# A change to a kernel

A Trainium2 kernel in raw Bass. Each change is traced through the code before it is run; then its result is given, and at the end why.

## The inputs

The reference program's inputs, by name, type and shape:

~~~text
x: float32 [32, 64, 256]
cond_64: float32 [32, 64]
mask_BxS_bf1: bool [32, 64]
L0_cond_g_norm: float32 [256]
L0_cond_Wq: float32 [256, 1024]
L0_cond_Wkv: float32 [256, 128]
L0_cond_q_scale: float32 [64]
L0_cond_k_scale: float32 [64]
L0_cond_null_attn_bias: float32 [16]
L0_cond_w0: float32 [1, 256]
L0_cond_b0: float32 [256]
L0_cond_g0: float32 [256]
L0_cond_w1: float32 [256, 256]
L0_cond_b1: float32 [256]
L0_cond_g1: float32 [256]
L0_cond_w2: float32 [256, 16]
L0_cond_b2: float32 [16]
L0_cond_Wout: float32 [1024, 256]
L0_cond_g_out: float32 [256]
L0_attn_Wq: float32 [256, 256]
L0_attn_Wk: float32 [256, 256]
L0_attn_Wv: float32 [256, 256]
L0_attn_Wo: float32 [256, 256]
L0_attn_decay_logit: float32 []
L0_attn_out_scale: float32 []
L0_cond2_wt: float32 [8, 256]
L0_cond2_wg: float32 [8, 64]
L0_cond2_w_gate: float32 [8, 256, 128]
L0_cond2_w_up: float32 [8, 256, 128]
L0_cond2_w_down: float32 [8, 128, 256]
L0_cond2_sw_gate: float32 [256, 256]
L0_cond2_sw_up: float32 [256, 256]
L0_cond2_sw_down: float32 [256, 256]
L0_ffn_W1: float32 [256, 1024]
L0_ffn_b1: float32 [1024]
L0_ffn_W2: float32 [1024, 256]
L0_ffn_b2: float32 [256]
~~~

## The kernel

This version passes the check below. Parts that the changes do not touch are left out, as marked.

~~~python
import concourse.bass as bass
from concourse import mybir
from contextlib import ExitStack
F32 = mybir.dt.float32
F32R = mybir.dt.float32r
U32 = mybir.dt.uint32
I32 = mybir.dt.int32
U8 = mybir.dt.uint8
ALU = mybir.AluOpType
ACT = mybir.ActivationFunctionType
AX_X = mybir.AxisListType.X
P = 128
B, S, D = (32, 64, 256)
T = B * S
NT = T // P
KD = D // P
H, DH = (16, 64)
HP = H // 2
NK = S + 1
QKV = H * DH + 2 * DH
NB3 = 3
QB = QKV // NB3
QH = QB // DH
PB = QH // 2
E, M = (8, 128)
# ... lines 26 to 31 left out
TG = GT // P
SB = GT // S
BATCHES = ((0, 8), (8, 8))
# ... lines 35 to 44 left out
BANK = 512
LATE = FB + E + B + KD * E
def adaln_attention_ffn(nc, a, out):
    ctx = ExitStack()
    with ctx:
        def sb(name, shape, dt=F32, scope=ctx):
            return scope.enter_context(nc.sbuf_tensor(name, shape, dt))
        xs = sb('xs', [P, NT, D])
        ident = sb('ident', [P, P])
# ... lines 54 to 87 left out
        with ExitStack() as first:
            def s1(name, shape, dt=F32):
                return sb(name, shape, dt, first)
# ... lines 91 to 93 left out
            wout_h = s1('wout_h', [P, HP, D], F32R)
            wout_l = s1('wout_l', [P, HP, D], F32R)
# ... lines 96 to 100 left out
            bias = s1('bias', [P, H, NK])
            biasm = s1('biasm', [P, H, NK])
            mneg = s1('mneg', [P, NT, NK])
            decay = s1('decay', [P, P])
            colsc = s1('colsc', [P, 32])
            half = s1('half', [P, H + 1])
# ... lines 107 to 112 left out
            xn = s1('xn', [P, D])
            xnT_h = s1('xnT_h', [P, KD, P], F32R)
            xnT_l = s1('xnT_l', [P, KD, P], F32R)
            sq = s1('sq', [P, H + 1, DH])
            ss = s1('ss', [P, H + 1])
            sc = s1('sc', [P, H + 1])
            rn = s1('rn', [P, H + 1])
# ... lines 120 to 127 stand in the diff
            mx = s1('mx', [P, H])
            pe = s1('pe', [P, H, NK])
            den = s1('den', [P, H])
            rden = s1('rden', [P, H])
            pr = s1('pr', [P, H * S])
# ... lines 133 to 139 left out
            with ExitStack() as early2:
# ... lines 141 to 146 left out
                w2p = s2('w2p', [P, KD, H])
                relT = s2('relT', [H, 2 * DH])
                goutr = s2('goutr', [P, D])
                nulls = s2('nulls', [P, 2 * DH + H])
                nkB, nullb, nvr = nulls[:, 0:DH], nulls[:, DH:DH + H], nulls[0:2, DH + H:2 * DH + H]
                nksq = s2('nksq', [P, DH])
                mask_u = s2('mask_u', [P, NT, S], U8)
                zeros = s2('zeros', [P, 2, 2, P])
            pT_h = s1('pT_h', [P, HP, P], F32R)
            pT_l = s1('pT_l', [P, HP, P], F32R)
            oT_h = s1('oT_h', [P, HP, P], F32R)
            oT_l = s1('oT_l', [P, HP, P], F32R)
# ... lines 159 to 180 left out
        with ExitStack() as routing:
            lg = sb('lg', [P, NT, E], scope=routing)
            score = sb('score', [P, NT, E], scope=routing)
# ... lines 184 to 215 left out
        bank = [ctx.enter_context(nc.psum_tensor(f'bank{i}', [P, BANK], F32)) for i in range(8)]
        xdram = nc.dram_tensor('slot_x', (ROWS, D), F32, kind='Internal')
        ydram = nc.dram_tensor('slot_y', (SLOTS * P, D), F32, kind='Internal')
        rel_dram = nc.dram_tensor('rel_scratch', (H, S, S), F32, kind='Internal')
        sems = {}
        for n in '''ld_x0 ld_x1 ld_x2 ld_rows ld_qkv ld_q2 ld_out ld_att ld_mlp ld_cols ld_mask ld_late st_rel ld_bias ld_u ld_f st_out
                    pc vc p_const p_tables p_ln    v_zero v_null  v_ln v_hn
                    v_rawqkv v_lower v_fold   v_decay  v_lin
# ... lines 224 to 230 stand in the diff
                    ohs rank_t pos tab st_zero st_x ld_xq0 ld_xq1 ld_xq2 ld_xq3 st_y0 st_y1 ld_g0 ld_g1 ld_g2 ld_g3
                    bx_t bxh bxl bgu_t bg ba bh bht_t bhh bhl bdn_t by
                    gate_t up_t gs lk hw hh hl down_t p ym yv yT_t yT_h yT_l f1_t fr fh fl f2_t obuf'''.split():
            sems[n] = ctx.enter_context(nc.semaphore('s_' + n))
        counted = {}
        def upto(name):
            counted[name] = counted.get(name, 0) + 1
            return counted[name]
        def due(count):
            return max(count, 0) if isinstance(count, int) else count
        def settle(e):
            e.memset(carrier[:, :], 0.0)
        GN, GO, KSC, QSC, DLG, OSC, NKC, NVC, G0, G1, B2C, NSS, NRN, KQS, LNV, LNR, GOS, NKK, NX, MXN, ABX, EXA, LNA, LND, EX1 = (0, 2, 4, 5, 6, 7, 8, 9, 10, 12, 14, 15, 16, 17, 18, 19, 20, 22, 23, 24, 25, 26, 27, 28, 29)
# ... lines 244 to 250 stand in the diff
        SPLIT0 = 0
        def at_step(mapping, i):
            if isinstance(i, int) and i in mapping:
                mapping[i]()
        def pipeline(e, body, after={}):
            def edge(i):
                body(i, i % 2, lambda off: 0 <= i + off < NT, divmod(i - SPLIT0, 2) if i >= SPLIT0 else None)
                at_step(after, i)
# ... lines 259 to 265 left out
        def batch_of(g):
            return [b for b, (t0, n) in enumerate(BATCHES) if t0 <= g * TG < t0 + n][0]
        def batch_bank(b):
            return bank[1 if b % 2 == 0 else 0]
        def x_parts(g, k):
            h, l = (x1A_h, x1A_l) if g < 2 else (x1B_h, x1B_l)
            at_g = slice(g % 2 * GT, (g % 2 + 1) * GT)
# ... lines 273 to 281 left out
        def split_passes(e, dst, stat, mov, start, stop, **kw):
            e.matmul(dst, stat[0], mov[0], start=start, stop=False, **kw)
            e.matmul(dst, stat[0], mov[1], start=False, stop=False, **kw)
# ... lines 285 to 292 left out
        def _(e):
# ... lines 294 to 299 left out
            e.dma_start(colsc[:, 0:B2C + 1], a['cols']).then_inc(sems['ld_cols'], 16)
            e.dma_start(nulls[:, :], a['nulls'].to_broadcast([P, 2 * DH + H])).then_inc(sems['ld_cols'], 16)
            e.dma_start(raw_qkv[:, :, H * DH:QKV], kp('c_Wkv')).then_inc(sems['ld_qkv'], 16)
            e.dma_start(raw_qkv[:, :, 2 * QB:H * DH], kp('c_Wq')[:, :, 2 * QB:H * DH]).then_inc(sems['ld_qkv'], 16)
            e.dma_start(raw_qkv[:, :, 0:2 * QB], kp('c_Wq')[:, :, 0:2 * QB]).then_inc(sems['ld_q2'], 16)
# ... lines 305 to 315 left out
            for b in range(2):
                e.dma_start(bias[b * S:(b + 1) * S, :, 0:S], rel_dram.ap().rearrange('h i j -> i h j')).then_inc(sems['ld_bias'], 16)
# ... lines 318 to 335 left out
            with e.Fori(0, ZPARTS) as x:
                e.wait_ge(sems['unit'], due(x + NS))
                load_unit(gate_e, up_e, down_e, bass.ds(x, 1))
                e.dma_start(zero_v[bass.ds(x, 1), :, :, :].rearrange('c p q d -> p (c q) d'), zrow[:, :].rearrange('p (o d) -> p o d', o=1).to_broadcast([P, ROWS // P // ZPARTS, D])).then_inc(sems['st_zero'], 16)
# ... lines 340 to 374 left out
        def _(e):
            def diagonal(t, pattern, base, cm):
                return e.affine_select(out=t, in_=t, compare_op=ALU.not_equal, fill=1.0, base=base, pattern=pattern, channel_multiplier=cm)
            e.memset(half[:, :], -0.5).then_inc(sems['pc'], 1)
            e.wait_ge(sems['pc'], upto('pc'))
            e.memset(posrow[:, :], 1.0).then_inc(sems['pc'], 1)
            e.wait_ge(sems['pc'], upto('pc'))
            e.iota(posrow[0:1, 0:DH], pattern=[[-1, DH]], base=S - 1, channel_multiplier=0, allow_small_or_imprecise_dtypes=True).then_inc(sems['pc'], 1)
            e.wait_ge(sems['pc'], upto('pc'))
            e.memset(ident[:, :], 0.0).then_inc(sems['pc'], 1)
            e.wait_ge(sems['pc'], upto('pc'))
            diagonal(ident[:, :], [[-1, P]], 0, 1).then_inc(sems['pc'], 1)
            e.wait_ge(sems['pc'], upto('pc'))
            def position_norm(n):
                e.wait_ge(sems['v_ln'], due(n + 1))
                e.tensor_tensor(col(LNR, DH), col(LNV, DH), half[0:DH, 0:1], ALU.pow).then_inc(sems['p_ln'], 1)
                e.wait_ge(sems['p_ln'], upto('p_ln'))
            def constants():
                e.memset(zeros[:, :, :, :], 0.0).then_inc(sems['pc'], 1)
                e.wait_ge(sems['pc'], upto('pc'))
                before = mneg[:, 0:2, 0:S]
                e.memset(before, 1.0).then_inc(sems['pc'], 1)
                e.wait_ge(sems['pc'], upto('pc'))
                e.tensor_copy(ones[:, :].rearrange('p (a b) -> p a b', b=S), before).then_inc(sems['pc'], 1)
                e.wait_ge(sems['pc'], upto('pc'))
                e.affine_select(out=before, in_=before, compare_op=ALU.is_gt, fill=0.0, base=0, pattern=[[S, 2], [1, S]], channel_multiplier=-1).then_inc(sems['pc'], 1)
# ... lines 401 to 408 stand in the diff
                e.wait_ge(sems['pc'], upto('pc'))
            def late_constants():
                e.wait_ge(sems['ld_mask'], 16 * 1)
                e.tensor_scalar(mneg[:, :, 0:S], mask_u[:, :, :], -1.0, BIG, ALU.add, ALU.mult).then_inc(sems['pc'], 1)
                e.wait_ge(sems['pc'], upto('pc'))
                e.memset(zrow[:, :], 0.0).then_inc(sems['pc'], 1)
                e.wait_ge(sems['pc'], upto('pc'))
                e.memset(cg[:, :, :, :], 0.0).then_inc(sems['pc'], 1)
                e.wait_ge(sems['pc'], upto('pc'))
                e.memset(pair_of[:, :], 0.0).then_inc(sems['pc'], 1)
                e.wait_ge(sems['pc'], upto('pc'))
                diagonal(pair_of[:, :].rearrange('p (a b) -> p a b', b=S), [[-1, 2], [0, S]], 0, 1).then_inc(sems['pc'], 1)
                e.wait_ge(sems['pc'], upto('pc'))
                e.iota(iota_j[:, :], pattern=[[1, SLOTS]], base=0, channel_multiplier=0, allow_small_or_imprecise_dtypes=True).then_inc(sems['pc'], 1)
                e.wait_ge(sems['pc'], upto('pc'))
                for n in range(WORD):
                    e.memset(powers[:, :].rearrange('p (w n) -> p w n', n=WORD)[:, :, n:n + 1], float(E ** n)).then_inc(sems['pc'], 1)
                    e.wait_ge(sems['pc'], upto('pc'))
                for b in range(NB):
                    e.memset(rmask[b][:, :, :], 1.0).then_inc(sems['pc'], 1)
                    e.wait_ge(sems['pc'], upto('pc'))
                    e.memset(rmask[b][:, :, 0:1], 0.0).then_inc(sems['pc'], 1)
                    e.wait_ge(sems['pc'], upto('pc'))
                e.iota(decay[:, :], pattern=[[-1, P]], base=-1, channel_multiplier=1, allow_small_or_imprecise_dtypes=True).then_inc(sems['pc'], 1)
                e.wait_ge(sems['pc'], upto('pc'))
                e.iota(iota_e[:, :], pattern=[[1, E]], base=0, channel_multiplier=0, allow_small_or_imprecise_dtypes=True).then_inc(sems['p_const'], 1)
                e.wait_ge(sems['p_const'], upto('p_const'))
            def after_norm0():
                constants()
                position_norm(1)
                e.wait_ge(sems['v_null'], 1)
                e.tensor_tensor(col(NRN), col(NSS), half[:, 0:1], ALU.pow).then_inc(sems['p_tables'], 1)
# ... lines 441 to 453 stand in the diff
            def first_bias():
                e.wait_ge(sems['ld_bias'], 16 * 2)
                mask_bias(0)
            after_keys = {0: first_bias}
            def after_first_scores():
# ... lines 459 to 461 left out
                e.wait_ge(sems['v_rawqkv'], due(NB3))
            def mask_decay():
                e.wait_ge(sems['a_decay'], 3)
                e.affine_select(out=decay[:, :], in_=decay[:, :], compare_op=ALU.is_gt, fill=0.0, base=0, pattern=[[-1, P]], channel_multiplier=1).then_inc(sems['pc'], 1)
                e.wait_ge(sems['pc'], upto('pc'))
                e.memset(decay[S:P, 0:S], 0.0).then_inc(sems['p_tables'], 1)
                e.wait_ge(sems['p_tables'], upto('p_tables'))
            def after_second_scores():
                e.wait_ge(sems['v_lower'], 1)
            def mask_bias(i):
                e.wait_ge(sems['sim'], due(NB3 * i))
                e.tensor_tensor(biasm[:, :, :], bias[:, :, :], (mneg[:, i:i + 1, :] if isinstance(i, int) else mneg[:, bass.ds(i, 1), :]).to_broadcast([P, H, NK]), ALU.add).then_inc(sems['biasm'], 1)
            def split_unit(u):
                e.wait_ge(sems['unit_h'], due(u + 1))
                e.tensor_tensor(at_tile(wu_l, u), stage[:, :], at_tile(wu_h, u).bitcast(F32), ALU.subtract).then_inc(sems['unit'], 1)
# ... lines 477 to 494 stand in the diff
                    e.wait_ge(sems['pT_t'], due(2 * (i - 1)))
                    e.tensor_tensor(pr[:, :].rearrange('p (h k) -> p h k', h=H), pe[:, :, 0:S], rden[:, :].rearrange('p (h o) -> p h o', o=1).to_broadcast([P, H, S]), ALU.mult).then_inc(sems['pr'], 1)
# ... lines 497 to 502 left out
                if live(0):
                    e.wait_ge(sems['mx'], due(i + 1))
                    e.tensor_tensor(sim[:, :, :], sim[:, :, :], mx[:, :].rearrange('p (h o) -> p h o', o=1).to_broadcast([P, H, NK]), ALU.subtract).then_inc(sems['simc'], 1)
# ... lines 506 to 512 stand in the diff
                    e.wait_ge(sems['xn'], due(i + 2))
                    e.tensor_tensor(rs1[:, :], ve1[:, :], half[:, 0:1], ALU.pow).then_inc(sems['ln1_rs'], 1)
# ... lines 515 to 518 left out
            for b, (t0, n) in enumerate(BATCHES):
# ... lines 520 to 539 left out
        def _(e):
# ... lines 541 to 550 left out
            def qkv_upper(c):
                for k in range(KD):
                    last = e.activation(wqkv_h[:, k, c * QB:(c + 1) * QB], raw_qkv[:, k, c * QB:(c + 1) * QB], ACT.Copy, scale=col(GN + k))
# ... lines 554 to 562 left out
            def wout_upper():
                e.wait_ge(sems['ld_out'], 16 * 1)
                e.activation(wout_h[:, :, :], raw_out[:, :, :], ACT.Copy).then_inc(sems['a_wouth'], 1)
                e.wait_ge(sems['a_wouth'], upto('a_wouth'))
            def wvo_upper():
                e.wait_ge(sems['v_fold'], 2 + KD)
                e.activation(wvo_h[:, :, :], wvo_f[:, :, :], ACT.Copy).then_inc(sems['a_tables'], 1)
                e.wait_ge(sems['a_tables'], upto('a_tables'))
            before_squares = {-1: before_first_squares, 0: wvo_upper, NT: lambda: x_upper(1)}
            def decay_exp():
                e.wait_ge(sems['v_decay'], 1)
                e.activation(col(EXA), col(ABX), ACT.Exp, scale=-1.0).then_inc(sems['a_decay'], 1)
                e.wait_ge(sems['a_decay'], upto('a_decay'))
            def decay_log():
                e.wait_ge(sems['v_decay'], 2)
                e.activation(col(LNA), col(EX1), ACT.Ln).then_inc(sems['a_decay'], 1)
                e.wait_ge(sems['a_decay'], upto('a_decay'))
            def decay_power():
                e.wait_ge(sems['v_decay'], 3)
                e.activation(decay[:, :], decay[:, :], ACT.Exp, scale=col(LND)).then_inc(sems['a_decay'], 1)
                e.wait_ge(sems['a_decay'], upto('a_decay'))
            def wt_upper():
                e.wait_ge(sems['ld_late'], 16 * 2)
                e.activation(wt_h[:, :, :], wt_raw[:, :, :], ACT.Copy).then_inc(sems['a_tables'], 1)
# ... lines 587 to 593 stand in the diff
                if live(1):
                    e.wait_ge(sems['xnT'], due(i + 2))
                    e.wait_ge(sems['qkv'], due(NB3 * (i + 1)))
                    e.activation(xnT_h[:, :, :], bank[0][:, 0:D].rearrange('p (k t) -> p k t', k=KD), ACT.Copy).then_inc(sems['xnT_h'], 1)
                if live(-3):
                    e.wait_ge(sems['rt_t'], due(i - 2))
                    e.wait_ge(sems['vo_t'], due(i - 3))
                    e.activation(rT_h[:, :, :], bank[7][:, 0:D].rearrange('p (k t) -> p k t', k=KD), ACT.Copy).then_inc(sems['rT_h'], 1)
                if live(-1):
                    e.wait_ge(sems['av_t'], due(2 * (i - 1)))
                    for c in range(2):
                        e.wait_ge(sems['pT_t'], due(2 * (i - 1) + c + 1))
                        e.activation(pT_h[:, 4 * c:4 * c + 4, :], bank[4 + c][:, :].rearrange('p (b t) -> p b t', b=4), ACT.Copy).then_inc(sems['pT_h'], 1)
                def z_copy():
                    e.wait_ge(sems['znT_t'], due(i - 1))
                    e.wait_ge(sems['sc_t'], due(i - 2))
# ... lines 610 to 616 stand in the diff
                        e.activation(sq[:, QH * c:QH * c + n, :], bank[1 + c][:, 0:n * DH].rearrange('p (h d) -> p h d', d=DH), ACT.Square).then_inc(sems['sq'], 1)
                        if m == 1 and live(-2):
                            z_copy()
                elif live(-2):
                    z_copy()
                if live(-1):
                    e.wait_ge(sems['wo_t'], due(i - 1))
                    for b in range(2):
                        e.wait_ge(sems['av_t'], due(2 * (i - 1) + b + 1))
                        e.activation(oT_h[:, :, b * S:(b + 1) * S], bank[6 + b][:, :].rearrange('p (c t) -> p c t', c=HP), ACT.Identity, bias=col(NVC)).then_inc(sems['oT_h'], 1)
                if live(0):
                    e.wait_ge(sems['simc'], due(i + 1))
                    e.wait_ge(sems['pr'], due(i))
                    e.activation(pe[:, :, :], sim[:, :, :], ACT.Exp).then_inc(sems['pe'], 1)
                if live(1):
                    e.wait_ge(sems['av_t'], due(2 * i))
                    e.wait_ge(sems['qkv'], due(NB3 * (i + 2)))
# ... lines 634 to 639 stand in the diff
                if part is not None and part[1] == 0:
                    u = part[0]
                    e.wait_ge(sems['ld_u'], 48 * (u + 1))
                    e.activation(at_tile(wu_h, u), stage[:, :], ACT.Copy).then_inc(sems['unit_h'], 1)
            def split_dense(c):
                e.wait_ge(sems['ld_f'], 16 * (2 if c < KD else 4))
                dst = w1_h[:, c, :] if c < KD else w2_h[:, (c - KD) * 4:(c - KD) * 4 + 4, :].rearrange('p k n -> p (k n)')
                e.activation(dst, fstage[:, c % 2, :], ACT.Copy).then_inc(sems['f_h'], 1)
            def x_upper(g):
                for k in range(KD):
                    e.wait_ge(sems['x1T_t'], due(KD * g + k + 1))
                    e.activation(x_parts(g, k)[0], bank[2 + k][:, :], ACT.Copy).then_inc(sems['x1T_h'], 1)
            def router_exp(b):
                t0, n = BATCHES[b]
                e.wait_ge(sems['lgs'], due(b + 1))
                e.activation(le[:, t0:t0 + n, :], lg[:, t0:t0 + n, :], ACT.Exp, scale=0.5).then_inc(sems['ra'], 1)
            def first_x():
                e.wait_ge(sems['lg_t'], 1)
                e.activation(cg[:, :, 0, :], bank[1][0:2, 0:NT * E].rearrange('p (t e) -> p t e', e=E), ACT.Copy).then_inc(sems['cg'], 1)
# ... lines 659 to 661 left out
            def unit_gate(n):
                e.wait_ge(sems['gate_t'], due(n + 1))
                e.wait_ge(sems['lk'], due(n))
                e.activation(gs[:, :], gate_bank(n)[:, :], ACT.Copy, scale=0.01).then_inc(sems['gs'], 1)
            def unit_upper(n):
# ... lines 667 to 669 left out
                e.activation(hh[:, n % 2, :], hw[:, n % 2, :], ACT.Copy).then_inc(sems['hh'], 1)
            def shared_out(g):
                e.wait_ge(sems['down_t'], due(NS * (g + 1)))
                for c in range(2):
                    e.activation(p_all[:, g * TG + 2 * c:g * TG + 2 * c + 2, :], bank[2 + c][:, :].rearrange('p (t n) -> p t n', t=2), ACT.Copy).then_inc(sems['p'], 1)
# ... lines 675 to 691 left out
            def slot_x(s):
                e.wait_ge(sems['bx_t'], due(s + 1))
                e.wait_ge(sems['bgu_t'], due(s - 1))
                e.activation(bxT_h[:, s % 2, :, :, :].rearrange('p t k m -> p (t k m)'), bank[s % 2][:, :], ACT.Copy).then_inc(sems['bxh'], 1)
            def slot_leak(s):
                e.wait_ge(sems['bgu_t'], due(s + 1))
                e.wait_ge(sems['ba'], due(s))
                e.activation(bg[:, :, :], bank[2 + s % 2][:, :].rearrange('p (t h m) -> p t h m', t=2, h=2)[:, :, 0, :], ACT.Copy, scale=0.01).then_inc(sems['bg'], 1)
            def slot_h(s):
                e.wait_ge(sems['bht_t'], due(s + 1))
                e.wait_ge(sems['bdn_t'], due(s - 1))
                e.activation(bhT_h[:, s % 2, :, :], bank[4 + s % 2][:, 0:2 * P].rearrange('p (t m) -> p t m', t=2), ACT.Copy).then_inc(sems['bhh'], 1)
            def slot_y(s):
                e.wait_ge(sems['bdn_t'], due(s + 1))
                e.wait_ge(sems[f'st_y{s % 2}'], 16 * (s // 2))
                e.activation(yb[:, s % 2, :, :], bank[6 + s % 2][:, :].rearrange('p (t n) -> p t n', t=2), ACT.Copy).then_inc(sems['by'], 1)
            e.activation(b2hl[:, :], b2r[:, :], ACT.Copy).then_inc(sems['b2_h'], 1)
# ... lines 709 to 726 left out
            def y_upper(g):
                for k in range(KD):
                    e.wait_ge(sems['yT_t'], due(KD * g + k + 1))
                    e.wait_ge(sems['f1_t'], due(FB * g))
                    e.activation(yT_h[:, k, :], bank[k][:, :], ACT.Copy).then_inc(sems['yT_h'], 1)
# ... lines 732 to 746 left out
        def _(e):
            e.wait_ge(sems['pc'], 5)
# ... lines 749 to 768 left out
            def after_first_stats():
                e.wait_ge(sems['ld_cols'], 16 * 2)
                e.tensor_scalar(col(KQS), col(KSC), col(QSC), 8.0, ALU.mult, ALU.mult).then_inc(sems['vc'], 1)
                e.wait_ge(sems['vc'], upto('vc'))
                e.tensor_scalar(col(NX), col(DLG), -1.0, None, ALU.mult).then_inc(sems['vc'], 1)
                e.wait_ge(sems['vc'], upto('vc'))
                e.tensor_tensor(col(ABX), col(NX), col(DLG), ALU.max).then_inc(sems['v_decay'], 1)
                e.wait_ge(sems['v_decay'], upto('v_decay'))
                position_scale(0)
            def after_first_xn():
# ... lines 779 to 782 left out
                e.tensor_scalar(nvhl[:, :], nvhl[:, :].bitcast(F32), ident[0:2, 0:1], None, ALU.mult).then_inc(sems['vc'], 1)
                e.wait_ge(sems['vc'], upto('vc'))
                e.scalar_tensor_tensor(nvhl[:, :], nvf[:, :], ident[0:2, 1:2], nvhl[:, :].bitcast(F32), ALU.mult, ALU.add).then_inc(sems['vc'], 1)
# ... lines 786 to 788 left out
                e.reduce_sum(col(NSS), nksq[:, :], AX_X).then_inc(sems['vc'], 1)
                e.wait_ge(sems['vc'], upto('vc'))
                e.tensor_scalar(col(NSS), col(NSS), 1e-24, None, ALU.max).then_inc(sems['v_null'], 1)
                e.wait_ge(sems['v_null'], upto('v_null'))
                e.wait_ge(sems['pc'], 6)
# ... lines 794 to 803 left out
            def bias_table():
                e.wait_ge(sems['t_mlp'], 3)
                e.tensor_scalar(relT[:, 0:DH], bank[7][0:H, 0:DH], col(B2C, H), None, ALU.add).then_inc(sems['v_lin'], 1)
                e.wait_ge(sems['v_lin'], upto('v_lin'))
                e.wait_ge(sems['p_tables'], 1)
                e.tensor_scalar(col(NKK), col(NKC), col(NRN), col(KQS), ALU.mult, ALU.mult).then_inc(sems['v_null'], 1)
                e.wait_ge(sems['v_null'], upto('v_null'))
            before_second_sums = {-1: bias_table}
            def fold_qk():
# ... lines 813 to 816 left out
                for k in range(KD):
                    e.scalar_tensor_tensor(mqk[:, k, :], bank[7][:, k * D:(k + 1) * D], col(GO + k), goutr[:, :], ALU.mult, ALU.mult).then_inc(sems['v_fold'], 1)
                    e.wait_ge(sems['v_fold'], upto('v_fold'))
            def decay_rate():
# ... lines 821 to 823 left out
                e.tensor_scalar(col(MXN), col(NX), 0.0, None, ALU.max).then_inc(sems['vc'], 1)
                e.wait_ge(sems['vc'], upto('vc'))
                e.wait_ge(sems['a_decay'], 2)
                e.tensor_tensor(col(LND), col(LNA), col(MXN), ALU.add).then_inc(sems['vc'], 1)
                e.wait_ge(sems['vc'], upto('vc'))
                e.tensor_scalar(col(LND), col(LND), -1.0, None, ALU.mult).then_inc(sems['v_decay'], 1)
# ... lines 830 to 834 left out
            def decay_sum():
                e.wait_ge(sems['a_decay'], 1)
                e.tensor_scalar(col(EX1), col(EXA), 1.0, None, ALU.add).then_inc(sems['v_decay'], 1)
                e.wait_ge(sems['v_decay'], upto('v_decay'))
            def decay_ready():
                e.wait_ge(sems['p_tables'], 3)
            before_retrieval = {0: lambda: [fold_vo(), wout_lower()], 3: decay_ready}
            def fold_vo():
                for k in range(KD):
                    e.tensor_tensor(col(GOS + k), col(GO + k), col(OSC), ALU.mult).then_inc(sems['vc'], 1)
                    e.wait_ge(sems['vc'], upto('vc'))
                e.wait_ge(sems['t_fold'], 3)
                e.tensor_scalar(wvo_f[:, 0, :], bank[6][:, 0:D], col(GOS), None, ALU.mult).then_inc(sems['vc'], 1)
                e.wait_ge(sems['vc'], upto('vc'))
                e.tensor_scalar(wvo_f[:, 1, :], bank[6][:, D:2 * D], col(GOS + 1), None, ALU.mult).then_inc(sems['v_fold'], 1)
# ... lines 850 to 861 left out
            def layer_norm_stats(src, n, t, m, ve_ready, ve, rs_taken):
# ... lines 863 to 865 left out
                e.bn_aggr(mv[:, n, :], st6[:, n, :]).then_inc(sems[m], 1)
                e.wait_ge(sems[m], due(2 * t + 2))
# ... lines 868 to 877 stand in the diff
                    e.tensor_scalar(xn[:, :], at_tile(xs, i + 1), mv[:, 0, 0:1], rs1[:, 0:1], ALU.subtract, ALU.mult).then_inc(sems['xn'], 1)
                at_step(after_xn, i)
                if live(0):
                    e.wait_ge(sems['v_h'], due(i + 1))
                    for b, r in ((0, 0), (0, 1), (1, 0), (1, 1)):
                        at_b = (slice(r * DH, (r + 1) * DH), par, b, slice(r * DH, (r + 1) * DH))
                        last = e.tensor_tensor(vblk_l[at_b], bank[NB3][b * S:(b + 1) * S, QB - DH:QB], vblk_h[at_b].bitcast(F32), ALU.subtract)
                    last.then_inc(sems['vblk'], 1)
# ... lines 886 to 891 left out
                at_step(before_retrieval, i)
                if live(-3):
                    e.wait_ge(sems['sc_t'], due(i - 2))
                    e.wait_ge(sems['rt_t'], due(i - 3))
                    e.scalar_tensor_tensor(at[:, :], bank[7][:, 0:P], D ** (-0.5), decay[:, :], ALU.mult, ALU.mult).then_inc(sems['at'], 1)
# ... lines 897 to 906 stand in the diff
                    e.tensor_scalar(zn[:, par, :], bank[6][:, 0:D], mv[:, 1, 0:1], rs2[:, 0:1], ALU.subtract, ALU.mult).then_inc(sems['zn'], 1)
                if live(0):
                    e.wait_ge(sems['sim'], due(NB3 * (i + 1)))
                    e.reduce_max(mx[:, :], sim[:, :, :], AX_X).then_inc(sems['mx'], 1)
                at_step(before_lower, i)
# ... lines 912 to 914 left out
                if live(-1):
                    for c in range(2):
                        e.wait_ge(sems['pT_h'], due(2 * (i - 1) + c + 1))
# ... lines 918 to 927 stand in the diff
                    sums(0)
                if live(2):
                    if isinstance(i, int):
                        e.wait_ge(sems['ld_x0' if i + 2 < 2 else 'ld_x1' if i + 2 < 4 else 'ld_x2'], 16 * 1)
                    e.wait_ge(sems['xn'], due(i + 2))
                    layer_norm_stats(at_tile(xs, i + 2), 0, i + 2, 'mv1', 'ln1_ve', ve1, 'ln1_rs')
# ... lines 934 to 939 stand in the diff
                        e.scalar_tensor_tensor(oT_l[:, :, b * S:(b + 1) * S], bank[6 + b][:, :].rearrange('p (c t) -> p c t', c=HP), col(NVC), oT_h[:, :, b * S:(b + 1) * S].bitcast(F32), ALU.add, ALU.subtract).then_inc(sems['oT_l'], 1)
                if live(0):
                    e.wait_ge(sems['pe'], due(i + 1))
                    e.reduce_sum(den[:, :], pe[:, :, :], AX_X).then_inc(sems['den'], 1)
                    e.wait_ge(sems['den'], due(i + 1))
                    e.wait_ge(sems['pr'], due(i))
                    e.reciprocal(rden[:, :], den[:, :]).then_inc(sems['rden'], 1)
                if live(-3):
                    e.wait_ge(sems['vo_t'], due(i - 2))
# ... lines 949 to 963 stand in the diff
                pick = lambda w1, w2: w1[:, c, :] if c < KD else w2[:, (c - KD) * 4:(c - KD) * 4 + 4, :].rearrange('p k n -> p (k n)')
                e.tensor_tensor(pick(w1_l, w2_l), fstage[:, c % 2, :], pick(w1_h, w2_h).bitcast(F32), ALU.subtract).then_inc(sems['f_l'], 1)
# ... lines 966 to 972 left out
            def over_experts(t, n):
                return t.rearrange('p (t o) -> p t o', o=1).to_broadcast([P, n, E])
            def rlink(ins):
                ins.then_inc(sems['vc'], 1)
                e.wait_ge(sems['vc'], upto('vc'))
            def router_logits(b):
                t0, n = BATCHES[b]
                ts = slice(t0, t0 + n)
# ... lines 981 to 984 left out
            def router_top(b):
                t0, n = BATCHES[b]
                ts = slice(t0, t0 + n)
# ... lines 988 to 990 left out
                rlink(e.tensor_tensor(score[:, ts, :], le[:, ts, :], over_experts(lrec[:, ts], n), ALU.mult))
                settle(e)
                for t in range(t0, t0 + n):
                    last = e.max(top[:, t, :], score[:, t, :])
# ... lines 995 to 1005 left out
                e.tensor_tensor_scan(cs[b][:, :, :].rearrange(flat), rmask[b][:, :, :].rearrange(flat), ohs[b][:, :, :].bitcast(F32).rearrange(flat), 0.0, ALU.mult, ALU.add).then_inc(sems['ohs'], 1)
# ... lines 1007 to 1123 left out
            def mix_second(g, t):
                i = g * TG + t
                e.wait_ge(sems['ym'], due(i + 1))
                e.scalar_tensor_tensor(yg[:, g % 2, 0, t, :], yg[:, g % 2, 1, t, :], topw[:, i, 1:2], yg[:, g % 2, 0, t, :], ALU.mult, ALU.add).then_inc(sems['yv'], 1)
# ... lines 1128 to 1135 left out
            for g in range(G):
# ... lines 1137 to 1145 left out
                for c in range(2):
                    i = g * TG + 2 * c
                    e.wait_ge(sems['f2_c'], due(2 * g + c + 1))
                    e.tensor_tensor(p_all[:, i:i + 2, :], bank[6 + c][:, :].rearrange('p (t n) -> p t n', t=2), xs[:, i:i + 2, :], ALU.add).then_inc(sems['obuf'], 1)
        @block.tensor
        def _(e):
            e.wait_ge(sems['pc'], 5)
# ... lines 1153 to 1173 left out
            after_xnT = {-1: first_hidden}
            def first_banks(m):
                if m == 0:
                    e.wait_ge(sems['pc'], 8)
# ... lines 1178 to 1183 left out
            def after_first_projection():
# ... lines 1185 to 1199 left out
                e.wait_ge(sems['p_tables'], 2)
# ... lines 1201 to 1204 left out
            def body(i, par, live, part):
                if live(-2):
                    e.wait_ge(sems['oT_h'], due(2 * (i - 1)))
                    e.wait_ge(sems['oT_l'], due(2 * (i - 1) - 1))
                    for c in range(HP):
                        upper_passes(e, bank[6][:, 0:D], (wout_h[:, c, :], wout_l[:, c, :]), oT_h[:, c, :], c == 0)
                    e.wait_ge(sems['oT_l'], due(2 * (i - 1)))
                    for c in range(HP):
                        last = e.matmul(bank[6][:, 0:D], oT_l[:, c, :], wout_h[:, c, :], start=False, stop=c == HP - 1)
                    last.then_inc(sems['wo_t'], 1)
                if live(0):
                    e.wait_ge(sems['kn2'], due(i + 1))
                    e.wait_ge(sems['znT'], due(i - 2))
                    e.transpose(bank[0][:, 0:P], kn2[:, :, :].rearrange('p a d -> p (a d)'), ident[:, :]).then_inc(sems['kT_t'], 1)
                    e.wait_ge(sems['x1'], due(i - 3))
                    e.wait_ge(sems['uT'], due(i - 2))
                    for c in (1, 0):
                        e.wait_ge(sems['qn'], due(NB3 * i + (NB3, 2)[c]))
                        for j in range(4):
# ... lines 1224 to 1252 stand in the diff
                        last = e.matmul(bank[7][:, k * P:(k + 1) * P], zn[:, 1 - par, k * P:(k + 1) * P], at[:, :], start=True, stop=True)
                    last.then_inc(sems['rt_t'], 1)
                at_step(while_retrieving, i)
                if live(-1):
                    e.wait_ge(sems['pr'], due(i))
                    e.wait_ge(sems['qT'], due(2 * (i + 1) if live(0) else 2 * NT))
                    e.wait_ge(sems['xnT_l'], due(i + 2 if live(1) else NT))
                    for c in range(2):
                        for j in range(4):
                            h = 8 * c + 2 * j
                            last = e.transpose(bank[4 + c][:, j * P:(j + 1) * P], pr[:, h * S:(h + 2) * S], ident[:, :])
                        last.then_inc(sems['pT_t'], 1)
                def z_transpose():
                    e.wait_ge(sems['zn'], due(i - 1))
                    e.wait_ge(sems['xnT_l'], due(i + 2 if live(1) else NT))
                    for k in range(KD):
                        last = e.transpose(bank[0][:, k * P:(k + 1) * P], zn[:, par, k * P:(k + 1) * P], ident[:, :])
                    last.then_inc(sems['znT_t'], 1)
                if live(1):
                    e.wait_ge(sems['xnT_l'], due(i + 2))
                    for m, c in enumerate(BANKS3):
                        e.wait_ge(sems['sim'], due(NB3 * i + m + 1))
                        at_step(before_bank[m], i)
                        for k in range(KD):
                            last = split_passes(e, bank[1 + c][:, 0:QB], (xnT_h[:, k, :], xnT_l[:, k, :]), (wqkv_h[:, k, c * QB:(c + 1) * QB], wqkv_l[:, k, c * QB:(c + 1) * QB]), k == 0, k == KD - 1)
                        if c == NB3 - 1:
                            last = e.matmul(bank[NB3][:, QB - DH:QB], ones[0:2, :], nvhl[:, :], start=False, stop=True, skip_group_check=True)
# ... lines 1280 to 1282 left out
                at_step(before_values, i)
                if live(-2) and (not live(1)):
                    z_transpose()
                if live(-1):
                    e.wait_ge(sems['pT_l'], due(2 * i))
                    e.wait_ge(sems['vblk'], due(i))
# ... lines 1289 to 1312 left out
            def logits(g):
# ... lines 1314 to 1316 left out
                lo = (g * TG - BATCHES[b][0]) * 2 * E
                e.matmul(batch_bank(b)[:, lo:lo + TG * 2 * E], pair_of[:, :], cg[:, g * TG:(g + 1) * TG, :, :], start=True, stop=False, skip_group_check=True)
                for t in range(TG):
                    dst = batch_bank(b)[:, lo + t * 2 * E:lo + (t + 1) * 2 * E]
# ... lines 1321 to 1325 left out
            def ranks(b):
                n = BATCHES[b][1]
                e.wait_ge(sems['ohs'], due(b + 1))
                dst = batch_bank(b)[:, BANK // 2:BANK // 2 + n * E].rearrange('p (e t) -> p e t', t=n)
# ... lines 1330 to 1332 left out
                e.matmul(dst, ones[:, :], cs[b][:, :, 0:n], start=False, stop=True, skip_group_check=True).then_inc(sems['rank_t'], 1)
# ... lines 1334 to 1348 left out
            def down(n):
# ... lines 1350 to 1353 left out
                for t in range(TG):
                    dst = bank[2 + t // 2][:, t % 2 * D:(t % 2 + 1) * D]
# ... lines 1356 to 1360 left out
                e.wait_ge(sems['sim'], due(NB3 * NT))
# ... lines 1362 to 1413 left out
            def slot_gate_up(s):
                e.wait_ge(sems['bxl'], due(s + 1))
                e.wait_ge(sems['bh'], due(s - 1))
                for t in range(2):
                    u = slot_unit(2 * s + t)
                    dst = bank[2 + s % 2][:, t * D:(t + 1) * D]
# ... lines 1420 to 1458 left out
            def y_transpose(g):
                e.wait_ge(sems['yT_l'], due(KD * g))
                for t in range(TG):
                    e.wait_ge(sems['yv'], due(TG * g + t + 1))
                    for k in range(KD):
                        ins = e.transpose(bank[k][:, t * P:(t + 1) * P], yg[:, g % 2, 0, t, k * P:(k + 1) * P], ident[:, :])
# ... lines 1465 to 1543 left out
~~~

## The check

Each version is built for the chip and then run in the instruction-level simulator with its race detector on. The run must end, and the outputs must be finite and agree with the reference within bounds. A version can fail by a data race, a semaphore race, a deadlock, NaN or inf, wrong values, a read of memory that it has not written, or a refusal by the build. The simulator fills memory that was never written with NaN and refuses most reads of bytes that still belong to an earlier tile. The race detector takes semaphore waits and drains, with what follows from them, as order. Queue order serves between TensorE's matmuls and transposes, except in the row-tile case below; on another engine it does not order a compute instruction's write after an earlier compute instruction's read, whatever the distance. It also counts as data races, when nothing orders them, two engines on one PSUM bank and 32-partition quadrant, reads included; two matmuls from different row tiles of one tiling mode into one bank and quadrant; and two Pool instructions in which different Q7 cores both read or both write the same 16 partitions, the cores being counted from each operand's start partition. A wait on an engine's compute instruction covers its earlier compute instructions. Most reads of SBUF or PSUM bytes last written under another tensor's name are refused, padding included.

## Change 1, to the kernel above

~~~diff
--- before.py
+++ after.py
@@ -120,8 +120,7 @@
             qn = s1('qn', [P, H, DH])
             kn2 = s1('kn2', [P, 2, DH])
             qT = s1('qT', [P, HP, P])
-            kT = s1('kT', [P, P])
-            kblk = s1('kblk', [P, 2, 2 * NK])
+            kh = s1('kh', [P, 2, NK])
             vblk_h = s1('vblk_h', [P, 2, 2, P], F32R)
             vblk_l = s1('vblk_l', [P, 2, 2, P], F32R)
             sim = s1('sim', [P, H, NK])
@@ -224,7 +223,7 @@
                     a_sil a_qkvh a_wouth  a_decay   a_tables
                     t_hT t_mlp t_fold    unit_h unit
                     mv1 ln1_ve ln1_rs xn xnT xnT_h xnT_l qkv sq ss ss_c rn qn kn2 v_h
-                    kT_t kT kblk vblk qT_t qT sim_t biasm sim mx simc pe den rden pr
+                    kT_t kh sc7 vblk qT_t qT sim_t biasm sim mx simc pe den rden pr
                     pT_t pT_h pT_l av_t oT_h oT_l wo_t mv2 ln2_ve ln2_rs zn
                     znT_t znT uT_t uT sc_t at rt_t rT_h rT_l vo_t x1
                     f_h f_l b2_h b2_hl x1T_t x1T_h x1T_l f2_c cg lg_t lgs ra
@@ -244,7 +243,15 @@
         def col(c, n=P):
             return colsc[0:n, c:c + 1]
         BANKS3 = tuple(reversed(range(NB3)))
-        NORM_PARTS = ((2 * QH, H + 1), (0, 2 * QH))
+        NORM_PARTS = ((2 * QH, H + 1), (QH, 2 * QH), (0, QH))
+        LAST_PAIR = HP - 1
+        def score_place(r, c):
+            return (bank[3], r * NK) if c == LAST_PAIR else (bank[2 - r], c * NK)
+        def score_part(t, m):
+            return t[:, 2 * LAST_PAIR:H, :] if m == 0 else t[:, m - 1:2 * LAST_PAIR:2, :]
+        def score_bank(m):
+            n = (2, LAST_PAIR, LAST_PAIR)[m]
+            return bank[3 - m][:, 0:n * NK].rearrange('p (h k) -> p h k', k=NK)
         FIRST_I, LAST_I = (-2, NT + 2)
         STEADY0, STEADY1 = (4, NT - 3)
         PAIRS = (STEADY1 - STEADY0 + 1) // 2
@@ -401,8 +408,6 @@
                 e.wait_ge(sems['pc'], upto('pc'))
                 e.tensor_copy(strict[:, :].rearrange('p (a b) -> p a b', b=S), before).then_inc(sems['pc'], 1)
                 e.wait_ge(sems['pc'], upto('pc'))
-                e.memset(kblk[:, :, :], 0.0).then_inc(sems['pc'], 1)
-                e.wait_ge(sems['pc'], upto('pc'))
                 e.memset(relT[:, :], -BIG).then_inc(sems['pc'], 1)
                 e.wait_ge(sems['pc'], upto('pc'))
                 e.memset(mneg[:, :, S:NK], 0.0).then_inc(sems['pc'], 1)
@@ -441,13 +446,10 @@
                 e.wait_ge(sems['p_tables'], upto('p_tables'))
                 late_constants()
             def after_first_projection():
-                e.wait_ge(sems['rn'], 2)
+                e.wait_ge(sems['rn'], NB3)
                 e.wait_ge(sems['ln1_rs'], 2)
                 e.wait_ge(sems['v_null'], 2)
-                for r in range(2):
-                    for b in range(2):
-                        last = e.tensor_copy(kblk[r * DH:(r + 1) * DH, b, r * NK + S:r * NK + S + 1], colsc[r * DH:(r + 1) * DH, NKK:NKK + 1])
-                last.then_inc(sems['p_tables'], 1)
+                e.tensor_copy(kh[:, :, S], colsc[:, NKK:NKK + 1].to_broadcast([P, 2])).then_inc(sems['p_tables'], 1)
                 e.wait_ge(sems['p_tables'], upto('p_tables'))
                 e.tensor_copy(bias[:, :, S:NK], nullb.rearrange('p (h o) -> p h o', o=1)).then_inc(sems['pc'], 1)
                 e.wait_ge(sems['pc'], upto('pc'))
@@ -477,18 +479,11 @@
             position_norm(0)
             def body(i, par, live, part):
                 if live(0):
-                    e.wait_ge(sems['kT'], due(i + 1))
-                    e.wait_ge(sems['sim_t'], due(NB3 * i))
-                    e.wait_ge(sems['rn'], due(2 * (i + 1)))
+                    e.wait_ge(sems['rn'], due(NB3 * (i + 1)))
                     e.wait_ge(sems['ln1_rs'], due(i + 2 if live(1) else NT))
                     if not (isinstance(i, int) and i == 0):
                         e.wait_ge(sems['biasm'], due(i + 1))
                     e.wait_ge(sems['pr'], due(i - 1))
-                    for r in range(2):
-                        head = slice(r * DH, (r + 1) * DH)
-                        last = e.tensor_tensor(kblk[head, :, r * NK:r * NK + S], kT[head, :].rearrange('p (b s) -> p b s', b=2), colsc[head, KQS:KQS + 1].rearrange('p (o s) -> p o s', o=1).to_broadcast([DH, 2, S]), ALU.mult)
-                    last.then_inc(sems['kblk'], 1)
-                    e.wait_ge(sems['kblk'], due(i + 1))
                 at_step(after_keys, i)
                 if live(-1):
                     e.wait_ge(sems['rden'], due(i))
@@ -506,7 +501,7 @@
                 if live(1):
                     e.wait_ge(sems['qn'], due(NB3 * (i + 1)))
                     for n, (lo, hi) in enumerate(NORM_PARTS):
-                        e.wait_ge(sems['ss_c'], due(2 * (i + 1) + n + 1))
+                        e.wait_ge(sems['ss_c'], due(NB3 * (i + 1) + n + 1))
                         e.tensor_tensor(rn[:, lo:hi], sc[:, lo:hi], half[:, lo:hi], ALU.pow).then_inc(sems['rn'], 1)
                 if live(2):
                     e.wait_ge(sems['ln1_ve'], due(i + 3))
@@ -587,7 +582,8 @@
                 e.wait_ge(sems['a_tables'], upto('a_tables'))
             def body(i, par, live, part):
                 if live(0):
-                    e.wait_ge(sems['sim_t'], due(NB3 * i))
+                    e.wait_ge(sems['kT_t'], due(i + 1))
+                    e.activation(kh[:, :, 0:S], bank[0][:, 0:P].rearrange('p (b s) -> p b s', b=2), ACT.Copy, scale=col(KQS)).then_inc(sems['kh'], 1)
                     for n, c in enumerate((1, 0)):
                         e.wait_ge(sems['qT_t'], due(2 * i + n + 1))
                         e.activation(qT[:, 4 * c:4 * c + 4, :], bank[4 + c][:, :].rearrange('p (b t) -> p b t', b=4), ACT.Copy).then_inc(sems['qT'], 1)
@@ -610,7 +606,7 @@
                     e.activation(znT[:, :, :], bank[0][:, 0:D].rearrange('p (k t) -> p k t', k=KD), ACT.Copy).then_inc(sems['znT'], 1)
                 at_step(before_squares, i)
                 if live(1):
-                    e.wait_ge(sems['ss'], due(2 * (i + 1)))
+                    e.wait_ge(sems['ss'], due(NB3 * (i + 1)))
                     for m, c in enumerate(BANKS3):
                         e.wait_ge(sems['qkv'], due(NB3 * (i + 1) + m + 1))
                         n = min(QH, H + 1 - QH * c)
@@ -634,6 +630,9 @@
                     for b, r in ((0, 0), (0, 1), (1, 0), (1, 1)):
                         last = e.activation(vblk_h[r * DH:(r + 1) * DH, 1 - par, b, r * DH:(r + 1) * DH], bank[NB3][b * S:(b + 1) * S, QB - DH:QB], ACT.Copy)
                     last.then_inc(sems['v_h'], 1)
+                    e.wait_ge(sems['rn'], due(NB3 * (i + 1) + 1))
+                    e.wait_ge(sems['kT_t'], due(i + 1))
+                    e.activation(kn2[:, :, :], bank[NB3][:, QB - 2 * DH:QB - DH].rearrange('p (o d) -> p o d', o=1).to_broadcast([P, 2, DH]), ACT.Copy, scale=rn[:, H:H + 1]).then_inc(sems['kn2'], 1)
                 if live(-2):
                     e.wait_ge(sems['uT_t'], due(i - 1))
                     e.activation(uT[:, :, :], bank[5][:, 0:D].rearrange('p (k t) -> p k t', k=KD), ACT.Copy).then_inc(sems['uT'], 1)
@@ -868,10 +867,6 @@
                 e.wait_ge(sems[rs_taken], due(t))
                 e.tensor_scalar(ve[:, :], mv[:, n, 1:2], EPS, None, ALU.add).then_inc(sems[ve_ready], 1)
             def body(i, par, live, part):
-                if live(0):
-                    e.wait_ge(sems['kT_t'], due(i + 1))
-                    e.wait_ge(sems['kblk'], due(i))
-                    e.tensor_copy(kT[:, :], bank[0][:, 0:P]).then_inc(sems['kT'], 1)
                 if live(1):
                     e.wait_ge(sems['ln1_rs'], due(i + 2))
                     e.wait_ge(sems['xnT'], due(i + 1))
@@ -897,10 +892,9 @@
                 if live(0):
                     e.wait_ge(sems['biasm'], due(i + 1))
                     e.wait_ge(sems['pe'], due(i))
-                    for m, c in enumerate(BANKS3):
-                        n = min(QH, H - QH * c)
+                    for m in range(NB3):
                         e.wait_ge(sems['sim_t'], due(NB3 * i + m + 1))
-                        e.tensor_tensor(sim[:, QH * c:QH * c + n, :], bank[1 + c][:, 0:n * NK].rearrange('p (h k) -> p h k', k=NK), biasm[:, QH * c:QH * c + n, :], ALU.add).then_inc(sems['sim'], 1)
+                        e.tensor_tensor(score_part(sim, m), score_bank(m), score_part(biasm, m), ALU.add).then_inc(sems['sim'], 1)
                 if live(-2):
                     e.wait_ge(sems['ln2_rs'], due(i - 1))
                     e.wait_ge(sems['rt_t'], due(i - 3))
@@ -918,10 +912,10 @@
                         e.tensor_tensor(pT_l[:, 4 * c:4 * c + 4, :], bank[4 + c][:, :].rearrange('p (b t) -> p b t', b=4), pT_h[:, 4 * c:4 * c + 4, :].bitcast(F32), ALU.subtract).then_inc(sems['pT_l'], 1)
                 def sums(n):
                     lo, hi = NORM_PARTS[n]
-                    e.wait_ge(sems['sq'], due(NB3 * (i + 1) + (1, NB3)[n]))
+                    e.wait_ge(sems['sq'], due(NB3 * (i + 1) + n + 1))
                     e.reduce_sum(ss[:, lo:hi], sq[:, lo:hi, :], AX_X).then_inc(sems['ss'], 1)
-                    e.wait_ge(sems['ss'], due(2 * (i + 1) + n + 1))
-                    e.wait_ge(sems['rn'], due(2 * (i + 1)))
+                    e.wait_ge(sems['ss'], due(NB3 * (i + 1) + n + 1))
+                    e.wait_ge(sems['rn'], due(NB3 * (i + 1)))
                     e.tensor_scalar(sc[:, lo:hi], ss[:, lo:hi], 1e-24, None, ALU.max).then_inc(sems['ss_c'], 1)
                 at_step(before_sums, i)
                 if live(1):
@@ -934,6 +928,7 @@
                 at_step(before_second_sums, i)
                 if live(1):
                     sums(1)
+                    sums(2)
                 if live(-1):
                     for b in range(2):
                         e.wait_ge(sems['oT_h'], due(2 * (i - 1) + b + 1))
@@ -949,15 +944,11 @@
                     e.tensor_tensor(at_tile(xs, i - 3), bank[4][:, 0:D], at_tile(xs, i - 3), ALU.add).then_inc(sems['x1'], 1)
                 at_step(before_norms, i)
                 if live(1):
-                    e.wait_ge(sems['rn'], due(2 * (i + 1) + 1))
-                    e.wait_ge(sems['kT_t'], due(i + 1))
-                    e.wait_ge(sems['v_h'], due(i + 2))
-                    e.tensor_scalar(kn2[:, :, :], bank[NB3][:, QB - 2 * DH:QB - DH].rearrange('p (o d) -> p o d', o=1).to_broadcast([P, 2, DH]), rn[:, H:H + 1], None, ALU.mult).then_inc(sems['kn2'], 1)
+                    e.wait_ge(sems['kn2'], due(i + 2))
                     e.wait_ge(sems['qT_t'], due(2 * (i + 1)))
-                    for c in BANKS3:
+                    for m, c in enumerate(BANKS3):
                         n = min(QH, H - QH * c)
-                        if c < NB3 - 1:
-                            e.wait_ge(sems['rn'], due(2 * (i + 2)))
+                        e.wait_ge(sems['rn'], due(NB3 * (i + 1) + m + 1))
                         e.tensor_tensor(qn[:, QH * c:QH * c + n, :], bank[1 + c][:, 0:n * DH].rearrange('p (h d) -> p h d', d=DH), rn[:, QH * c:QH * c + n].rearrange('p (h o) -> p h o', o=1).to_broadcast([P, n, DH]), ALU.mult).then_inc(sems['qn'], 1)
             def split_dense(c):
                 e.wait_ge(sems['f_h'], due(c + 1))
@@ -1224,29 +1215,46 @@
                             h = 8 * c + 2 * j
                             last = e.transpose(bank[4 + c][:, j * P:(j + 1) * P], qn[:, h:h + 2, :].rearrange('p h d -> p (h d)'), ident[:, :])
                         last.then_inc(sems['qT_t'], 1)
-                if live(1):
-                    e.wait_ge(sems['xn'], due(i + 2))
-                    e.wait_ge(sems['kT'], due(i + 1))
-                    for k in range(KD):
-                        last = e.transpose(bank[0][:, k * P:(k + 1) * P], xn[:, k * P:(k + 1) * P], ident[:, :])
-                    last.then_inc(sems['xnT'], 1)
-                at_step(after_xnT, i)
                 if live(-3):
                     e.wait_ge(sems['uT'], due(i - 2))
                     e.wait_ge(sems['oT_l'], due(2 * (i - 1) if live(-2) else 2 * NT))
                     for k in range(KD):
                         last = e.matmul(bank[7][:, 0:P], znT[:, k, :], uT[:, k, :], start=k == 0, stop=k == KD - 1)
                     last.then_inc(sems['sc_t'], 1)
+                def score(r, c):
+                    dst, lo = score_place(r, c)
+                    head = slice(r * DH, (r + 1) * DH)
+                    for b in range(2):
+                        last = e.matmul(dst[b * S:(b + 1) * S, lo:lo + NK], qT[head, c, b * S:(b + 1) * S], kh[head, b, :], start=True, stop=True)
+                    return last
+                def xn_transpose(k):
+                    if live(1):
+                        e.wait_ge(sems['xn'], due(i + 2))
+                        e.wait_ge(sems['kh'], due(i + 1))
+                        ins = e.transpose(bank[0][:, k * P:(k + 1) * P], xn[:, k * P:(k + 1) * P], ident[:, :])
+                        if k == KD - 1:
+                            ins.then_inc(sems['xnT'], 1)
                 if live(0):
-                    e.wait_ge(sems['kblk'], due(i + 1))
+                    e.wait_ge(sems['kh'], due(i + 1))
                     e.wait_ge(sems['vblk'], due(i + 1))
-                    for c in reversed(range(HP)):
-                        if c % 4 == 3:
-                            e.wait_ge(sems['qT'], due(2 * i + (1 if c > 4 else 2)))
-                        for b in range(2):
-                            last = e.matmul(bank[1 + c // PB][b * S:(b + 1) * S, c % PB * 2 * NK:(c % PB + 1) * 2 * NK], qT[:, c, b * S:(b + 1) * S], kblk[:, b, :], start=True, stop=True)
-                        if c % PB == 0:
-                            last.then_inc(sems['sim_t'], 1)
+                    e.wait_ge(sems['qT'], due(2 * i + 1))
+                xn_transpose(0)
+                if live(0):
+                    score(0, LAST_PAIR).then_inc(sems['sc7'], 1)
+                    for c in (6, 5, 4):
+                        for r in (1, 0):
+                            score(r, c)
+                    e.wait_ge(sems['sc7'], due(i + 1))
+                    e.wait_ge(sems['qT'], due(2 * i + 2))
+                xn_transpose(1)
+                at_step(after_xnT, i)
+                if live(0):
+                    score(1, LAST_PAIR).then_inc(sems['sim_t'], 1)
+                    for c in (3, 2, 1, 0):
+                        for r in range(2):
+                            last = score(r, c)
+                            if c == 0:
+                                last.then_inc(sems['sim_t'], 1)
                 if live(-3):
                     e.wait_ge(sems['at'], due(i - 2))
                     for k in range(KD):
~~~

### Trace

1. Hunks in order.
- Buffers: `kT`, `kblk` go; `kh` [P,2,65] comes. Semaphores `kh`, `sc7` replace `kT`, `kblk`.
- `NORM_PARTS` has three parts; `score_place` sends pair 7 to bank 3, other pairs to bank `2 - r`.
- Pool setup: the `kblk` memset (one `pc` increment) goes; the null key is copied to `kh[:, :, S]`; `rn` wait 2 becomes 3.
- Pool body: the `kblk` build and its waits on `kT`, `sim_t`, `kblk` go; `ss_c` counts in threes.
- ScalarE: the `sim_t` wait goes; new `kh` copy from bank 0; `ss` in threes; new `kn2` copy from bank 3.
- VectorE: `kT` copy goes; `sim` adds use `score_part`; `sums(2)` added; `kn2` goes; `qn` waits `rn` per bank.
- TensorE: 64-row score matmuls, `xn` transposes interleaved, new `sc7` wait.

2. Constants: QKV = 1152, QB = 384, QH = 6, NK = 65, LAST_PAIR = 7, BANKS3 = (2,1,0). NORM_PARTS = (12,17), (6,12), (0,6), matching the squares for c = 2, 1, 0, so `sq` count 3(i+1)+n+1 fits `sums(n)`. `rn` rises by 3 a tile: tile 0 (i = -1) gives 1..3, tile 15 ends at 48. Pool waits `ss_c` 3(i+1)+n+1; ScalarE's `ss` wait 3(i+1) covers the previous tile's three sums before `sq` is rewritten. The counts agree.

3. Values. `qT[head, c]` holds head 2c+r on partitions 64r..64r+63. `kn2` duplicates the key, so both halves of bank 0 hold kT and `kh[head, b, :]` is right for either r. `score_part(sim, 0)` is heads 14, 15 at bank 3 columns 0 and 65. m = 1 is heads 0,2,..,12 from bank 2 (r = 0); m = 2 is heads 1,..,13 from bank 1 (r = 1). Width 7·65 = 455 ≤ 512. Every matmul has `start=True, stop=True`; the Trainium skill, "PSUM — Partial Sum Buffer", states the first flag clears bits and not data, so neighbouring columns survive.

4. `kh` writes. Does the dropped `sim_t` wait leave the write unordered after tile i-1's score reads? ScalarE in body i-1 runs `e.wait_ge(sems['simc'], due(i + 1))`, which follows `mx`, then `sim` ≥ 3i, then `sim_t` ≥ 3i, the last score matmul. That closes it for `kh` and `qT`. Column S is written by Pool and TensorE waits `p_tables` ≥ 2 in `after_first_projection`; where that hook is called is left out. The bank 0 read by `kh` precedes `xn_transpose` through `e.wait_ge(sems['kh'], due(i + 1))`; at i = -1 that is 0 and no `kh` copy exists.

5. The removed `pc` increment. Before `constants()` `pc` is 5. Old sequence: zeros 6, `before` 7, `ones` 8, select 9, `strict` 10, `kblk` 11. The printed foreign waits are 5, 6 and 8, all below the removed one. Pool's own waits use `upto`. Unaffected.

6. `kn2` on ScalarE, body i, tile i+1. It waits `rn` 3(i+1)+1 (part 12..17 holds column H) and `kT_t` i+1 for the previous transpose read. Deadlock? `rn` needs `sums(0)`, which needs `sq`, issued earlier on ScalarE; Pool before it waits `mx` i+1 and `qn` 3(i+1), neither behind this point. VectorE reads bank 3 only after `kn2` ≥ i+2. Pool's next write of `rn` waits `qn` 3(i+2), which follows `kn2`. Closed. `uT` now sits behind `kn2`; `sc_t` of the next body needs it, with no cycle back.

7. Banks 1–3 before the scores. The readers are `sq`, `kn2`, `qn`, `vblk_l`. TensorE waits `qn` ≥ 3i+3 before the c = 0 transposes and `vblk` ≥ i+1 before scoring. VectorE reads bank 3 at `sim_t` 3i+1, raised by `score(1, 7)`, the last bank 3 write; bank 2 at 3i+2 from `score(0, 0)`; bank 1 at 3i+3. While VectorE reads bank 3 TensorE writes only banks 2 and 1. Three increments a tile, 48 at i = 15.

8. Row tiles. r = 0 uses array rows 0..63, r = 1 rows 64..127. Bank 2 receives only r = 0, bank 1 only r = 1. Bank 3 receives both, on the same partitions. The Trainium skill, "PSUM — Partial Sum Buffer", states different row tiles may not access one bank at once and software must synchronise them. `score(0, LAST_PAIR).then_inc(sems['sc7'], 1)` sits on the b = 1 matmul, and `e.wait_ge(sems['sc7'], due(i + 1))` precedes `score(1, LAST_PAIR)`. The Trainium skill, "TensorE: Matmul & The Clock Gate", states matmuls end in program order, so b = 0 is covered. Values: 1 at i = 0, 16 at i = 15. Across tiles, `score(1, 7)` of tile i precedes `score(0, 7)` of tile i+1 through `sim` ≥ 3i+1 awaited before the projection into bank 3.

9. Does the projection's write order hold with the new bank mapping? Projection m writes bank 1+c = 3, 2, 1 after `sim` ≥ 3i+m+1; `score_bank(m)` is `bank[3 - m]`, the same order. The two-row matmul `ones[0:2, :]` into bank 3 is ordered before the scores by `v_h` and `vblk`. Closed.

10. Removed Pool waits. After `kblk` Pool waited on its own instruction, `e.wait_ge(sems['kblk'], due(i + 1))`, covering all earlier Pool work. The kept waits `rn`, `ln1_rs`, `biasm`, `pr` i-1 cover those writes. `pr` written in body i: its `pe` and `rden` come through `rden` ≥ i, its readers through `pT_t`. At i = 0 `first_bias` reads `bias` after `ld_bias`, its column S after the `pc` self-wait, and writes `biasm` fresh. The subtraction on `sim` waits `mx`. `pr` of body i-1 to `pr` of body i: `rden` of tile i-1 waits `pr` ≥ i-1, which orders them.

11. Removed VectorE waits. `v_h` ≥ i+2 is implied by `kn2`, later on ScalarE. Bank 0: the old VectorE `kT` read is gone. ScalarE's `kh` read against VectorE's `xnT_l` read of bank 0: the previous one precedes `z_transpose` or the projection on TensorE, hence `kT_t`; the next follows `xnT`, which follows `kh`. Moving `sc_t` ahead of the `xn` transposes: the bank 7 write follows `qn` ≥ 3i+3, raised at the end of VectorE's body i-1, after its bank 7 readers; ScalarE's are covered by `kn2` ≥ i+1. The `after_xnT` hook at i = -1 still follows both transposes; its body is left out.

12. Legality. Operands start at partitions 0 or 64, outputs at 0 or 64; scales are [P,1] fp32 in SBUF; `col(KQS)` is written before `xn`/`ss` chains that reach `kT_t`. Pool touches no PSUM, and its copy starts both operands at partition 0. SBUF use shrinks.

13. No fault found on the printed lines. The riskiest new access is `score(1, LAST_PAIR)` into bank 3 from the second row tile, closed by the `sc7` wait. Remaining doubt lies with the hook placements left out. The forecast is a pass.

Verdict before the run: it passes the check (chance of passing: 70 in 100).

### Result

The version passed the check. It also gave the right result on a Trainium2 chip.

## Why change 1 passed

A near version failed with a data race:

~~~text
PsumBankConflict: PSUM bank conflict (core 0): PE WRITE(bank3) and the earlier PE WRITE(bank3) both use PSUM bank 3, partitions 0-31, and nothing orders them: the earlier instruction is PE instruction #54 and engine PE is only synchronized with PE instructions through #48. PSUM collision: two Tensor Engine matmuls from different row tiles (stationary operands at SBUF partitions 0 and 64, tiling mode 64x64) write the same PSUM bank quadrant (partitions 0-63 and 0-63) without ordering. The PE array runs different row tiles of one tiling mode concurrently; on trn2 this is NRT error 1004 (PSUM_COLLISION) at 4 or more fp32 columns per matmul and silently wrong sums at 1-2 columns.
[cut]
~~~

From that version to this one:

~~~diff
--- before.py
+++ after.py
@@ -224,5 +224,5 @@
                     t_hT t_mlp t_fold    unit_h unit
                     mv1 ln1_ve ln1_rs xn xnT xnT_h xnT_l qkv sq ss ss_c rn qn kn2 v_h
-                    kT_t kh vblk qT_t qT sim_t biasm sim mx simc pe den rden pr
+                    kT_t kh sc7 vblk qT_t qT sim_t biasm sim mx simc pe den rden pr
                     pT_t pT_h pT_l av_t oT_h oT_l wo_t mv2 ln2_ve ln2_rs zn
                     znT_t znT uT_t uT sc_t at rt_t rT_h rT_l vo_t x1
@@ -1241,15 +1241,14 @@
                 xn_transpose(0)
                 if live(0):
-                    score(0, LAST_PAIR)
-                    score(1, LAST_PAIR - 1)
-                    score(0, LAST_PAIR - 1)
-                    score(1, LAST_PAIR).then_inc(sems['sim_t'], 1)
-                    for c in (5, 4):
-                        for r in range(2):
+                    score(0, LAST_PAIR).then_inc(sems['sc7'], 1)
+                    for c in (6, 5, 4):
+                        for r in (1, 0):
                             score(r, c)
+                    e.wait_ge(sems['sc7'], due(i + 1))
                     e.wait_ge(sems['qT'], due(2 * i + 2))
                 xn_transpose(1)
                 at_step(after_xnT, i)
                 if live(0):
+                    score(1, LAST_PAIR).then_inc(sems['sim_t'], 1)
                     for c in (3, 2, 1, 0):
                         for r in range(2):
~~~

The riskiest place is bank 3. Each score matmul now contracts over 64 rows, `qT[head, c, b * S:(b + 1) * S]` with `head` starting at partition 0 or 64, so r = 0 and r = 1 are different row tiles. `score_place` gives bank 2 to r = 0 and bank 1 to r = 1, but for `c == LAST_PAIR` sends both to `bank[3]`, columns 0 and 65, on the same partitions.

The rule comes from the Trainium skill, "PSUM — Partial Sum Buffer": different row tiles may not access one bank at once, and software must synchronise them. The message agrees.

The lines that keep it right are `score(0, LAST_PAIR).then_inc(sems['sc7'], 1)` and `e.wait_ge(sems['sc7'], due(i + 1))` ahead of `score(1, LAST_PAIR)`. The increment sits on the b = 1 matmul and covers b = 0 before it.

The near version had no `sc7`. It only placed `score(1, LAST_PAIR - 1)` and `score(0, LAST_PAIR - 1)` between the two bank 3 writers, and queue distance is not order across row tiles. The message names bank 3, stationary operands at partitions 0 and 64, outputs on partitions 0-63, and PE instruction #54 with synchronisation only through #48: likely the b = 0 matmuls of `score(0, LAST_PAIR)` and `score(1, LAST_PAIR)`. The near version on a chip: not run.

The trace in hindsight. Step 8 decided it, by the right cause; `sc7` recounts to 1 at i = 0 and 16 at i = 15.

Step 7 is false in "TensorE writes only banks 2 and 1": after the scores TensorE can also write bank 7 (`rt_t`), which waits on `at` and not on `sim`. Bank 3 stays untouched until `sim` ≥ 3i+1, so the conclusion holds. Its list of readers before the scores also leaves out ScalarE's `vblk_h` copies, which read `bank[NB3]`; VectorE waits `v_h` ≥ i+1 for them before it raises `vblk`, so the `vblk` wait still puts the scores behind that read.

Steps 4, 11 and 12 rested on left-out lines: the placement of `after_first_projection`, the `xnT_l` read and the `after_xnT` body, and the placement of the `col(KQS)` write. Step 5 covered printed `pc` waits alone. The pass with the race detector on settles these for the check.

To carry over. When a change splits a matmul into 64-row operands starting at partitions 0 and 64, list the PSUM bank and quadrant each row tile writes. Where two row tiles share one, look for an increment on the first tile's last matmul and a TensorE wait before the second; other matmuls in between do not order them.
